# Graph layer: neighbour maximum, linear, ReLU, residual and normalisation

A Trainium2 kernel in raw Bass, and a series of changes to it. Each change is traced through the code, then its result is given.

The kernel walks the node tiles of 128 rows and aggregates, for each row, the features of its first neighbours by a maximum, then applies a linear map, ReLU, a residual and a normalisation. The sync block loads adjacency and feature tiles. The tensor and scalar blocks turn the adjacency signs into neighbour ranks through three shared ps_work banks, and pick matmuls against a three-part bf16 copy of the features fetch the first L neighbours of each group of GB 128-node blocks. The vector block extracts the remaining indices, gpsimd gathers those rows with G indirect DMAs per tile, and rows flagged in doubt are redone by a full gather in an If. Each engine runs its own software-pipelined loop with stages lagged by 0 to 9 tiles, and counting semaphores order every buffer and bank between engines.

## The inputs

The reference program's inputs, by name, type and shape:

~~~text
x: float32 [8, 2048, 256]
adj: int32 [8, 2048, 2048]
L0_gnn_W: float32 [512, 256]
L0_gnn_b: float32 [256]
~~~

## The kernel

This version passes the check below.

~~~python
from contextlib import ExitStack
import concourse.bass as bass
from concourse import mybir
from concourse.alu_op_type import AluOpType as ALU
P = 128
S = 25
MADE = 36
TOP = 32
U = 4
PEELED = 3
L = 2
GB = 1
G = 8
RG = -(-G // 8)
EPS = 1e-5
BIG = 3.0e38
CODE = 64
ECAP = 64
ACT = mybir.ActivationFunctionType
F32 = mybir.dt.float32
BF16 = mybir.dt.bfloat16
I32 = mybir.dt.int32
AX_X = mybir.AxisListType.X
AX_XY = mybir.AxisListType.XY
def build(nc: bass.Bass, x: bass.AP, adj: bass.AP, w: bass.AP, bias: bass.AP, out: bass.AP):
    B, N, C = x.shape
    OUT = w.shape[1]
    NT = B * N // P
    KB = N // P
    KC = C // P
    NQ = KB // 4
    W8 = P // 8
    NW = KB * W8
    NCH = L * KB // GB // 4
    TURNS = KB // U
    LAST = NT + 8
    x_rows = x.rearrange("b n c -> (b n) c")
    adj_rows = adj.rearrange("b n m -> (b n) m")
    out_rows = out.rearrange("b n c -> (b n) c")
    with ExitStack() as ctx:
        def sb(name, shape, dt=F32):
            return ctx.enter_context(nc.sbuf_tensor(name, shape, dt))
        def pb(name, shape, dt=F32):
            return ctx.enter_context(nc.psum_tensor(name, shape, dt))
        def sem(name):
            return ctx.enter_context(nc.semaphore(name))
        def sems(name, n):
            return [sem(f"{name}{k}") for k in range(n)]
        ident = sb("ident", [P, P])
        ident_h = sb("ident_h", [P, P], BF16)
        rank_all = sb("rank_all", [P, P], BF16)
        rank_kept = sb("rank_kept", [P, P], BF16)
        half = sb("half", [P, P], BF16)
        rank_bias = sb("rank_bias", [P, GB])
        left_of = sb("left_of", [P, KB, P], BF16)
        spread = sb("spread", [P, KB, P], BF16)
        in_all_row = sb("in_all_row", [P, 1], BF16)
        word_of = sb("word_of", [P, W8 + 1], BF16)
        key_base = sb("key_base", [P, KB, W8])
        bits = sb("bits", [P, 8], I32)
        idx_base = sb("idx_base", [P, NT])
        ones = sb("ones", [P, P])
        zeros = sb("zeros", [P, C])
        eps_sb = sb("eps_sb", [P, 1])
        kept_edge = sb("kept_edge", [P, 1])
        ecap_sb = sb("ecap_sb", [P, 1])
        w_sb = sb("w_sb", [P, 2 * KC, OUT])
        bias_sb = sb("bias_sb", [1, OUT])
        adj_sb = sb("adj_sb", [P, 2, N], I32)
        sign_sb = sb("sign_sb", [P, N], BF16)
        mask = sb("mask", [P, KB, P], BF16)
        left = sb("left", [P, P], BF16)
        kept = sb("kept", [P, KB, P], BF16)
        rank = sb("rank", [P, KB, P], BF16)
        pick = sb("pick", [P, 2, L, KB, P], BF16)
        rest = sb("rest", [P, KB, P], BF16)
        xp = sb("xp", [P, KB, 3, C], BF16)
        xp_next = sb("xp_next", [P, KB, 3, C], BF16)
        x_piece = sb("x_piece", [P, 2, C])
        left_over = sb("left_over", [P, C])
        x_sb = sb("x_sb", [P, U, C])
        key = sb("key", [P, KB, W8])
        words = sb("words", [P, 8 * RG])
        words_i = sb("words_i", [P, 8 * RG], I32)
        shifted = sb("shifted", [P, 8 * RG, 8], I32)
        word_place = sb("word_place", [P, 8 * RG], I32)
        cand = sb("cand", [P, 8 * RG, 8])
        found = sb("found", [P, 8 * RG])
        missing = sb("missing", [P, 8 * RG])
        idx = sb("idx", [P, 2, 8 * RG], I32)
        rows = sb("rows", [P, 2, G + NCH, C])
        crowded = sb("crowded", [P, 4])
        above = sb("above", [P, 4])
        row_max = sb("row_max", [P, C])
        least = sb("least", [P, 1])
        doubt = sb("doubt", [P, 2, U])
        again = sb("again", [1, 2], I32)
        agg = sb("agg", [P, U, C])
        score = sb("score", [P, N], I32)
        score_f = score[:].bitcast(F32)
        top = sb("top", [P, TOP])
        filled = sb("filled", [P, TOP])
        idx_all = sb("idx_all", [P, TOP], I32)
        floor = sb("floor", [P, 2])
        rows_all = sb("rows_all", [P, S, C])
        place = rows_all[:, 0:N // C, :].rearrange("p k c -> p (k c)")
        hT = sb("hT", [P, 2 * KC, P])
        z = sb("z", [P, 2, OUT])
        stats = sb("stats", [P, 6])
        mv = sb("mv", [P, 2, 2])
        std = sb("std", [P, 2])
        scale = sb("scale", [P, 2, 2])
        res = sb("res", [P, 2, OUT])
        ps_pick = [pb(f"ps_pick{k}", [P, 4, C]) for k in range(2)]
        ps_work = [pb(f"ps_work{k}", [P, 4 * P]) for k in range(3)]
        ORDER = ("mask0", "mask1", "hT", "row0", "row1", "row2", "row3", "group0", "group1", "group2", "group3", "y")
        bank = {name: ps_work[k % 3] for k, name in enumerate(ORDER)}
        ps_mask = [bank[f"mask{h}"][:].bitcast(BF16).rearrange("p (k r) -> p k r", k=8) for h in range(2)]
        ps_row = [bank[f"row{q}"][:].rearrange("p (k r) -> p k r", k=4) for q in range(NQ)]
        ps_group = [bank[f"group{q}"][:].rearrange("p (k r) -> p k r", k=4) for q in range(NQ)]
        ps_hT = bank["hT"][:].rearrange("p (k r) -> p k r", k=4)
        ps_y = bank["y"][:, 0:OUT]
        ps_misc = pb("ps_misc", [P, 512])
        n_words = KB * (W8 + 1)
        ps_words = ps_misc[:, 0:n_words].rearrange("p (k w) -> p k w", k=KB)
        ps_left = ps_misc[:, n_words:n_words + P]
        ps_count = ps_misc[:, n_words + P:n_words + P + 1]
        ps_again = ps_misc[0:1, n_words + P + 2:n_words + P + 2 + U]
        adj_in = sems("adj_in", 2)
        piece_in = sems("piece_in", 2)
        x_in = sems("x_in", U)
        w_in = sem("w_in")
        first_in = sem("first_in")
        rows_in = sems("rows_in", 2)
        out_done = sems("out_done", 2)
        constants = sem("constants")
        halves = sem("halves")
        sign_done = sem("sign_done")
        mask_t = sems("mask_t", 2)
        mask_done = sems("mask_done", 2)
        left_sum = sem("left_sum")
        left_done = sem("left_done")
        rank_sum = sems("rank_sum", NQ)
        kept_done = sems("kept_done", NQ)
        code_sum = sems("code_sum", NQ)
        rank_done = sems("rank_done", NQ)
        pick_done = sem("pick_done")
        words_sum = sem("words_sum")
        words_read = sem("words_read")
        chunk_done = sems("chunk_done", NCH)
        chunk_max = sems("chunk_max", NCH)
        zeroed = sem("zeroed")
        idx_ready = sem("idx_ready")
        gather_begun = sem("gather_begun")
        cut_begun = sem("cut_begun")
        redo_begun = sem("redo_begun")
        reduced = sem("reduced")
        doubt_ready = sem("doubt_ready")
        again_sum = sem("again_sum")
        again_ready = sem("again_ready")
        reviewed = sem("reviewed")
        all_adj_in = sem("all_adj_in")
        place_ready = sem("place_ready")
        all_idx_ready = sem("all_idx_ready")
        all_rows_in = sem("all_rows_in")
        all_reduced = sem("all_reduced")
        parts_done = sem("parts_done")
        xp_ready = sem("xp_ready")
        hT_sum = sem("hT_sum")
        hT_done = sem("hT_done")
        y_sum = sem("y_sum")
        residual_done = sem("residual_done")
        std_done = sem("std_done")
        scale_done = sem("scale_done")
        res_done = sem("res_done")
        dve_step = sem("dve_step")
        pool_step = sem("pool_step")
        block = ctx.enter_context(nc.Block())
        def steps(eng, step, last=LAST):
            for s in range(KB):
                step(s // U, s % U, None)
            with eng.Fori(1, B) as g:
                for u in range(U):
                    step(TURNS * g, u, g)
                with eng.Fori(1, TURNS) as k:
                    for u in range(U):
                        step(TURNS * g + k, u, None)
            for s in range(NT, last):
                step(s // U, s % U, None)
        def flat_steps(eng, step, last=LAST):
            for s in range(PEELED * U):
                step(s // U, s % U)
            with eng.Fori(PEELED, NT // U) as i:
                for u in range(U):
                    step(i, u)
            for s in range(NT, last):
                step(s // U, s % U)
        def lagged(i, u, lag):
            if isinstance(i, int):
                t = U * i + u - lag
                return divmod(t, U) if 0 <= t < NT else None
            return i + (u - lag) // U, (u - lag) % U
        def done(eng, sm, t, ago=0):
            if not isinstance(t, int) or t >= ago:
                eng.wait_ge(sm, t - ago + 1)
        def used(i, u):
            return U // 2 * i + u // 2
        @block.sync
        def _(sp):
            sp.dma_start(w_sb[:], w.rearrange("(k p) o -> p k o", p=P)).then_inc(w_in, 16)
            sp.dma_start(bias_sb[:], bias.rearrange("(a o) -> a o", a=1)).then_inc(w_in, 16)
            sp.dma_start(rows_all[:, 0:KB, :], x[0].rearrange("(k p) c -> p k c", p=P)).then_inc(first_in, 16)
            def load_adj(i, u):
                t, b = U * i + u, u % 2
                done(sp, sign_done, t, 2)
                sp.dma_start(adj_sb[:, b, :], adj_rows[bass.ds(t * P, P), :]).then_inc(adj_in[b], 16)
            def load_piece(i, u):
                t, b = U * i + u, u % 2
                done(sp, parts_done, t, 2)
                sp.dma_start(x_piece[:, b, :], x_rows[bass.ds((t + KB) * P, P), :]).then_inc(piece_in[b], 16)
            def load_x(i, u):
                t = U * i + u
                done(sp, residual_done, t, U)
                sp.dma_start(x_sb[:, u, :], x_rows[bass.ds(t * P, P), :]).then_inc(x_in[u], 16)
            def step(i, u, pieces=True):
                if lagged(i, u, 0):
                    load_adj(i, u)
                    if pieces:
                        load_piece(i, u)
                own = lagged(i, u, 6)
                if own:
                    load_x(*own)
            for s in range(PEELED * U):
                step(s // U, s % U)
            with sp.Fori(PEELED, NT // U - TURNS) as i:
                for u in range(U):
                    step(i, u)
            with sp.Fori(NT // U - TURNS, NT // U) as i:
                for u in range(U):
                    step(i, u, False)
            for s in range(NT, NT + 6):
                step(s // U, s % U, False)
        @block.gpsimd
        def _(pool):
            made = 0
            def then(ins):
                nonlocal made
                made += 1
                ins.then_inc(constants, 1)
                pool.wait_ge(constants, made)
            def select(ap, pattern, op, fill, base=0, cm=0):
                then(pool.affine_select(out=ap, in_=ap, pattern=pattern, compare_op=op, fill=fill, base=base,
                                        channel_multiplier=cm))
            for m in (ident, ident_h):
                then(pool.memset(m[:], 0.0))
                select(m[:], [[-1, P]], ALU.not_equal, 1.0, cm=1)
            for m, one, diag in ((rank_all, 1.0, 1.0 - 4 * CODE), (rank_kept, 0.5, 0.5 + CODE)):
                then(pool.memset(m[:], one))
                select(m[:], [[1, P]], ALU.is_ge, 0.0, cm=-1)
                select(m[:], [[-1, P]], ALU.not_equal, diag, cm=1)
            then(pool.memset(half[:], 0.5))
            then(pool.memset(left_of[:], 1.0))
            select(left_of[:], [[-1, KB], [1, P]], ALU.is_gt, 0.0)
            then(pool.memset(spread[:], -1.0))
            select(spread[:], [[-1, KB], [0, P]], ALU.is_equal, 0.0, cm=1)
            then(pool.memset(in_all_row[:], 1.0))
            select(in_all_row[:], [[0, 1]], ALU.is_equal, 0.0, base=-KB, cm=1)
            then(pool.memset(word_of[:, 0:W8], 0.0))
            then(pool.memset(word_of[:, W8:W8 + 1], 1.0))
            for k in range(8):
                select(word_of[:, 0:W8], [[-8, W8]], ALU.not_equal, float(2 ** k), base=-k, cm=1)
            for ap, pattern, base, cm in ((key_base[:], [[-256, NW]], 256 * NW, 0), (bits[:], [[1, 8]], 0, 0),
                                          (idx_base[:], [[N, B], [0, KB]], N, 0),
                                          (rank_bias[:], [[P, GB]], 1, 1)):
                then(pool.iota(ap, pattern=pattern, base=base, channel_multiplier=cm,
                               allow_small_or_imprecise_dtypes=True))
            for ap, value in ((ones[:], 1.0), (zeros[:], 0.0), (eps_sb[:], EPS), (ecap_sb[:], float(ECAP)),
                              (kept_edge[:], S - 4 * CODE - ECAP + 0.5)):
                then(pool.memset(ap, value))
            assert made == MADE, made
            def cut(i, u, k):
                t, b = U * i + u, u % 2
                n = 0
                def then(ins):
                    nonlocal n
                    n += 1
                    ins.then_inc(pool_step, 1)
                    pool.wait_ge(pool_step, n)
                pool.wait_ge(piece_in[b], 16 * (used(i, u) + 1))
                pool.sem_inc(cut_begun, 1)
                part = [xp_next[:, bass.ds(U * k + u, 1), q, :].rearrange("p a c -> p (a c)") for q in range(3)]
                then(pool.tensor_copy(part[0], x_piece[:, b, :]))
                then(pool.tensor_tensor(left_over[:], x_piece[:, b, :], part[0], ALU.subtract))
                then(pool.tensor_copy(part[1], left_over[:]))
                then(pool.tensor_tensor(left_over[:], left_over[:], part[1], ALU.subtract))
                then(pool.tensor_copy(part[2], left_over[:]))
                pool.sem_inc(parts_done, 1)
                pool.sem_clear(pool_step)
            def gather(i, u):
                t, b = U * i + u, u % 2
                done(pool, idx_ready, t)
                done(pool, zeroed, t)
                pool.sem_inc(gather_begun, 1)
                for k in range(G):
                    pool.indirect_dma_start(
                        out=rows[:, b, k, :], out_offset=None, in_=x_rows,
                        in_offset=bass.IndirectOffsetOnAxis(ap=idx[:, b, k:k + 1], axis=0),
                        bounds_check=B * N - 1, oob_is_err=False,
                    ).then_inc(rows_in[b], 16)
            def redo(i):
                pool.wait_ge(again_ready, i + 1)
                pool.sem_inc(redo_begun, 1)
                flag = pool.value_load(again[0:1, 0:1], min_val=0, max_val=U * P)
                with pool.If(flag > 0):
                    for u in range(U):
                        t = U * i + u
                        if u > 0:
                            pool.wait_ge(all_reduced, t)
                            pool.sem_inc(redo_begun, 1)
                        pool.iota(place, pattern=[[-1, N]], base=N, channel_multiplier=0,
                                  allow_small_or_imprecise_dtypes=True).then_inc(place_ready, 1)
                        pool.dma_start(score[:], adj_rows[bass.ds(t * P, P), :]).then_inc(all_adj_in, 16)
                        pool.wait_ge(all_idx_ready, t + 1)
                        pool.sem_inc(redo_begun, 1)
                        for k in range(S):
                            pool.indirect_dma_start(
                                out=rows_all[:, k, :], out_offset=None, in_=x_rows,
                                in_offset=bass.IndirectOffsetOnAxis(ap=idx_all[:, k:k + 1], axis=0),
                            ).then_inc(all_rows_in, 16)
                with pool.Else():
                    pool.inc_swdge_sem([all_adj_in], [16 * U])
                    pool.inc_swdge_sem([all_rows_in], [16 * S * U])
                pool.wait_ge(reviewed, i + 1)
            def step(i, u, k=None, g=0):
                if u == U - 1 and lagged(i, 0, U):
                    redo(i - 1)
                two = lagged(i, u, 2)
                if two:
                    gather(*two)
                if k is not None:
                    if u == 0:
                        pool.wait_ge(xp_ready, g + 1)
                    cut(i, u, k)
            for u in range(U):
                step(0, u, 0)
            with pool.Fori(1, TURNS) as k:
                for u in range(U):
                    step(k, u, k)
            with pool.Fori(1, B - 1) as g:
                with pool.Fori(0, TURNS) as k:
                    for u in range(U):
                        step(TURNS * g + k, u, k, g)
            with pool.Fori(NT // U - TURNS, NT // U) as i:
                for u in range(U):
                    step(i, u)
            for s in range(NT, LAST):
                step(s // U, s % U)
        @block.vector
        def _(dve):
            dve.wait_ge(constants, MADE)
            dve.tensor_scalar(rank_bias[:], rank_bias[:], 0.5, None, ALU.mult).then_inc(halves, 1)
            n = 0
            def then(ins):
                nonlocal n
                n += 1
                ins.then_inc(dve_step, 1)
                dve.wait_ge(dve_step, n)
            def fresh():
                nonlocal n
                dve.sem_clear(dve_step)
                n = 0
            first = rows_all[:, 0:KB, :]
            dve.wait_ge(first_in, 16)
            then(dve.tensor_copy(xp[:, :, 0, :], first))
            then(dve.tensor_tensor(first, first, xp[:, :, 0, :], ALU.subtract))
            then(dve.tensor_copy(xp[:, :, 1, :], first))
            then(dve.tensor_tensor(first, first, xp[:, :, 1, :], ALU.subtract))
            then(dve.tensor_copy(xp[:, :, 2, :], first))
            dve.sem_inc(xp_ready, 1)
            fresh()
            def new_parts(g):
                dve.wait_ge(parts_done, KB * g)
                dve.wait_ge(chunk_done[NCH - 1], KB * g)
                then(dve.tensor_copy(xp[:], xp_next[:]))
                dve.sem_inc(xp_ready, 1)
                fresh()
            def selects(i, u):
                t, b = U * i + u, u % 2
                done(dve, rank_done[NQ - 1], t)
                for q in range(L):
                    dve.tensor_scalar(pick[:, b, q, :, :], rank[:], float(CODE + 1 + q), None,
                                      ALU.is_equal).then_inc(dve_step, 1)
                dve.tensor_scalar(rest[:], rank[:], float(CODE + 1 + L), None, ALU.is_ge).then_inc(dve_step, 1)
                nonlocal n
                n += L + 1
                dve.wait_ge(dve_step, n)
                dve.sem_inc(pick_done, 1)
                fresh()
            def extract(i, u):
                t, b = U * i + u, u % 2
                done(dve, words_sum, t)
                then(dve.scalar_tensor_tensor(out=key[:], in0=ps_words[:, :, 0:W8], scalar=0.0, in1=key_base[:],
                                              op0=ALU.is_gt, op1=ALU.mult))
                then(dve.tensor_tensor(key[:], ps_words[:, :, 0:W8], key[:], ALU.add))
                then(dve.tensor_reduce(crowded[:, u:u + 1], ps_words[:, :, W8], AX_X, ALU.add))
                then(dve.tensor_scalar(above[:, u:u + 1], ps_count, float(ECAP - S) - 0.5, None, ALU.is_lt))
                dve.sem_inc(words_read, 1)
                for r in range(RG):
                    eight = words[:, 8 * r:8 * r + 8]
                    then(dve.max(out=eight, in_=key[:]))
                    if r < RG - 1:
                        then(dve.match_replace(out=key[:], in_to_replace=eight, in_values=key[:], imm_value=0.0))
                then(dve.tensor_copy(words_i[:], words[:]))
                shape = (P, 8 * RG, 8)
                then(dve.tensor_tensor(shifted[:], words_i[:].unsqueeze(2).broadcast_to(shape),
                                       bits[:].unsqueeze(1).broadcast_to(shape), ALU.logical_shift_right))
                then(dve.tensor_scalar(shifted[:], shifted[:], 1, None, ALU.bitwise_and))
                then(dve.tensor_scalar(word_place[:], words_i[:], 8, 3, ALU.logical_shift_right,
                                       ALU.logical_shift_left))
                then(dve.tensor_tensor(cand[:], word_place[:].unsqueeze(2).broadcast_to(shape),
                                       bits[:].unsqueeze(1).broadcast_to(shape), ALU.subtract))
                then(dve.tensor_tensor(cand[:], cand[:], shifted[:], ALU.mult))
                for r in range(RG):
                    eight = found[:, 8 * r:8 * r + 8]
                    then(dve.max(out=eight, in_=cand[:]))
                    if r < RG - 1:
                        then(dve.match_replace(out=cand[:], in_to_replace=eight, in_values=cand[:], imm_value=0.0))
                then(dve.tensor_scalar(missing[:], found[:], 0.0, -1.0e6, ALU.is_equal, ALU.mult))
                then(dve.scalar_tensor_tensor(out=found[:], in0=found[:], scalar=idx_base[:, bass.ds(t, 1)],
                                              in1=missing[:], op0=ALU.subtract, op1=ALU.add))
                then(dve.tensor_scalar(idx[:, b, :], found[:], -1.0, None, ALU.mult))
                dve.sem_inc(idx_ready, 1)
                fresh()
            def chunk(i, u, c):
                t, b = U * i + u, u % 2
                done(dve, chunk_done[c], t)
                dve.tensor_reduce(rows[:, b, G + c, :], ps_pick[c % 2][:].rearrange("p o c -> p c o"), AX_X,
                                  ALU.max).then_inc(chunk_max[c], 1)
            def reduce(i, u):
                t, b = U * i + u, u % 2
                dve.wait_ge(rows_in[b], 16 * G * (used(i, u) + 1))
                done(dve, chunk_max[NCH - 1], t)
                done(dve, hT_sum, t, U)
                then(dve.tensor_reduce(row_max[:], rows[:, b, :, :].rearrange("p k c -> p c k"), AX_X, ALU.max))
                dve.sem_inc(reduced, 1)
                then(dve.tensor_scalar(agg[:, u, :], row_max[:], 0.0, None, ALU.max, ALU.min, accum_out=least[:]))
                then(dve.tensor_scalar(crowded[:, u:u + 1], crowded[:, u:u + 1], G + 0.5, None, ALU.is_gt))
                then(dve.scalar_tensor_tensor(out=least[:], in0=least[:], scalar=0.0, in1=above[:, u:u + 1],
                                              op0=ALU.is_le, op1=ALU.mult))
                then(dve.tensor_tensor(doubt[:, 0, u:u + 1], least[:], crowded[:, u:u + 1], ALU.max))
                if u == U - 1:
                    dve.sem_inc(doubt_ready, 1)
                fresh()
            def redo(i, u):
                t = U * i + u
                dve.wait_ge(all_adj_in, 16 * (t + 1))
                dve.wait_ge(place_ready, t + 1)
                then(dve.scalar_tensor_tensor(out=score_f, in0=score[:], scalar=0.0, in1=place,
                                              op0=ALU.not_equal, op1=ALU.mult))
                for r in range(TOP // 8):
                    eight = top[:, 8 * r:8 * r + 8]
                    then(dve.max(out=eight, in_=score_f))
                    if r < TOP // 8 - 1:
                        then(dve.match_replace(out=score_f, in_to_replace=eight, in_values=score_f, imm_value=0.0))
                then(dve.scalar_tensor_tensor(out=filled[:], in0=top[:], scalar=0.0,
                                              in1=top[:, 0:1].broadcast_to((P, TOP)),
                                              op0=ALU.is_equal, op1=ALU.mult))
                then(dve.tensor_tensor(filled[:], filled[:], top[:], ALU.add))
                then(dve.tensor_scalar(filled[:], filled[:], 1.0, -1.0, ALU.max, ALU.mult))
                then(dve.tensor_scalar(floor[:, 0:1], top[:, S:S + 1], 0.0, -BIG, ALU.is_gt, ALU.mult))
                then(dve.tensor_scalar(floor[:, 1:2], top[:, 0:1], 0.0, BIG, ALU.is_gt, ALU.mult))
                then(dve.tensor_scalar(idx_all[:], filled[:], idx_base[:, bass.ds(t, 1)], None, ALU.add))
                dve.sem_inc(all_idx_ready, 1)
                dve.wait_ge(all_rows_in, 16 * S * (t + 1))
                then(dve.tensor_reduce(row_max[:], rows_all[:].rearrange("p k c -> p c k"), AX_X, ALU.max))
                dve.sem_inc(all_reduced, 1)
                then(dve.tensor_scalar(agg[:, u, :], row_max[:], floor[:, 0:1], floor[:, 1:2], ALU.max, ALU.min))
                fresh()
            def review(i):
                dve.wait_ge(again_sum, i + 1)
                then(dve.tensor_reduce(again[:, 0:1], ps_again, AX_X, ALU.max))
                dve.sem_inc(again_ready, 1)
                flag = dve.value_load(again[0:1, 0:1], min_val=0, max_val=U * P)
                fresh()
                with dve.If(flag > 0):
                    for u in range(U):
                        redo(i, u)
                with dve.Else():
                    dve.sem_inc(place_ready, U)
                    dve.sem_inc(all_idx_ready, U)
                    dve.sem_inc(all_reduced, U)
                dve.sem_inc(reviewed, 1)
            def residual(i, u):
                t, b = U * i + u, u % 2
                done(dve, y_sum, t)
                done(dve, res_done, t, 2)
                then(dve.scalar_tensor_tensor(out=z[:, b, :], in0=ps_y, scalar=0.0,
                                              in1=x_sb[:, u, :], op0=ALU.max, op1=ALU.add))
                then(dve.bn_stats(out=stats[:], in_=z[:, b, :]))
                then(dve.bn_aggr(out=mv[:, b, :], in_=stats[:]))
                dve.sem_inc(residual_done, 1)
                fresh()
            def scales(i, u):
                t, b = U * i + u, u % 2
                done(dve, std_done, t)
                then(dve.reciprocal(scale[:, b, 0:1], std[:, b:b + 1]))
                then(dve.scalar_tensor_tensor(out=scale[:, b, 1:2], in0=mv[:, b, 0:1], scalar=-1.0,
                                              in1=scale[:, b, 0:1], op0=ALU.mult, op1=ALU.mult))
                dve.sem_inc(scale_done, 1)
                fresh()
            def step(i, u, graph):
                one, two, three, eight = (lagged(i, u, k) for k in (1, 2, 3, 8))
                if graph is not None and u == 2:
                    new_parts(graph)
                if eight:
                    residual(*eight)
                if u == U - 1 and lagged(i, 0, U):
                    review(i - 1)
                if two:
                    extract(*two)
                    for c in range(NCH - 2):
                        chunk(*two, c)
                if one:
                    selects(*one)
                if two:
                    for c in range(NCH - 2, NCH):
                        chunk(*two, c)
                if three:
                    reduce(*three)
                if eight:
                    scales(*eight)
            steps(dve, step)
        @block.scalar
        def _(act):
            act.wait_ge(halves, 1)
            def signs(i, u):
                t, b = U * i + u, u % 2
                act.wait_ge(adj_in[b], 16 * (used(i, u) + 1))
                done(act, mask_t[1], t, 1)
                act.activation(sign_sb[:], adj_sb[:, b, :], ACT.Sign).then_inc(sign_done, 1)
            def masks(i, u):
                t = U * i + u
                if not isinstance(t, int) or t > 0:
                    act.wait_ge(rank_sum[NQ - 1], t)
                for h in range(2):
                    done(act, mask_t[h], t)
                    act.activation(mask[:, 8 * h:8 * h + 8, :], ps_mask[h], ACT.Square).then_inc(mask_done[h], 1)
            def lefts(i, u):
                t = U * i + u
                done(act, left_sum, t)
                act.activation(left[:], ps_left, ACT.Relu, scale=-1.0,
                               bias=ecap_sb[:, 0:1]).then_inc(left_done, 1)
            def keeps(i, u):
                t = U * i + u
                for q in range(NQ):
                    done(act, rank_sum[q], t)
                    if q == 0:
                        done(act, code_sum[NQ - 1], t, 1)
                    act.activation(kept[:, 4 * q:4 * q + 4, :], ps_row[q], ACT.Sign, scale=-1.0,
                                   bias=kept_edge[:, 0:1]).then_inc(kept_done[q], 1)
            def ranks(i, u):
                t = U * i + u
                for q in range(NQ):
                    done(act, code_sum[q], t)
                    if q == 0:
                        done(act, pick_done, t, 1)
                    for k in range(GB):
                        last = act.activation(rank[:, 4 * q + k:4 * q + 4:GB, :], ps_group[q][:, k::GB, :],
                                              ACT.Identity, bias=rank_bias[:, k:k + 1])
                        if k == GB - 1:
                            last.then_inc(rank_done[q], 1)
            def zero_rows(i, u):
                t, b = U * i + u, u % 2
                done(act, reduced, t, 2)
                act.activation(rows[:, b, 0:G, :], zeros[:].unsqueeze(1).broadcast_to((P, G, C)),
                               ACT.Copy).then_inc(zeroed, 1)
            def columns(i, u):
                t = U * i + u
                done(act, hT_sum, t)
                done(act, y_sum, t, 1)
                act.copy(hT[:], ps_hT).then_inc(hT_done, 1)
            def deviation(i, u):
                t, b = U * i + u, u % 2
                done(act, residual_done, t)
                act.activation(std[:, b:b + 1], mv[:, b, 1:2], ACT.Sqrt, bias=eps_sb[:, 0:1]).then_inc(std_done, 1)
            def normalise(i, u):
                t, b = U * i + u, u % 2
                done(act, scale_done, t)
                if not isinstance(i, int) or U * i + u >= 2:
                    act.wait_ge(out_done[b], 16 * used(i, u))
                act.activation(res[:, b, :], z[:, b, :], ACT.Identity, bias=scale[:, b, 1:2],
                               scale=scale[:, b, 0:1]).then_inc(res_done, 1)
                done(act, res_done, t)
                act.dma_start(out_rows[bass.ds(t * P, P), :], res[:, b, :]).then_inc(out_done[b], 16)
            def step(i, u):
                now, one, two, seven, eight, nine = (lagged(i, u, k) for k in (0, 1, 2, 7, 8, 9))
                if two:
                    zero_rows(*two)
                if one:
                    masks(*one)
                if eight:
                    deviation(*eight)
                if now:
                    signs(*now)
                if one:
                    lefts(*one)
                if seven:
                    columns(*seven)
                if one:
                    keeps(*one)
                    ranks(*one)
                if nine:
                    normalise(*nine)
            flat_steps(act, step, LAST + 1)
            for o in out_done:
                act.wait_ge(o, 16 * NT // 2)
        @block.tensor
        def _(pe):
            pe.wait_ge(constants, MADE)
            pe.wait_ge(w_in, 32)
            pe.wait_ge(xp_ready, 1)
            def flip(i, u):
                t = U * i + u
                done(pe, sign_done, t)
                for h in range(2):
                    done(pe, rank_done[2 + h], t, 1)
                    for k in range(8):
                        c = 8 * h + k
                        last = pe.transpose(ps_mask[h][:, k, :], sign_sb[:, c * P:(c + 1) * P], ident_h[:])
                    last.then_inc(mask_t[h], 1)
            def count_left(i, u):
                t = U * i + u
                done(pe, words_read, t, 1)
                for c in range(KB):
                    if c % 8 == 0:
                        done(pe, mask_done[c // 8], t)
                    last = pe.matmul(ps_left, left_of[:, c, :], mask[:, c, :], start=(c == 0), stop=(c == KB - 1))
                last.then_inc(left_sum, 1)
            def rank_in_row(i, u, q):
                t = U * i + u
                if q == 0:
                    done(pe, left_done, t)
                elif q == 2:
                    if not isinstance(t, int) or t >= 6:
                        pe.wait_ge(hT_done, t - 5)
                    else:
                        done(pe, rank_done[1], t, 1)
                elif q == 3:
                    done(pe, kept_done[0], t)
                pe.matmul(ps_row[q], rank_all[:], mask[:, 4 * q:4 * q + 4, :], start=True, stop=False)
                for k in range(4):
                    last = pe.matmul(ps_row[q][:, k, :], spread[:, 4 * q + k, :], left[:], start=False, stop=(k == 3))
                last.then_inc(rank_sum[q], 1)
            def rank_in_group(i, u, q):
                t = U * i + u
                done(pe, kept_done[q], t)
                if q < 3:
                    done(pe, kept_done[q + 1], t)
                else:
                    done(pe, rank_done[0], t)
                last = pe.matmul(ps_group[q], rank_kept[:], kept[:, 4 * q:4 * q + 4, :], start=True, stop=(GB == 1))
                for k in range(1, GB):
                    for j in range(k):
                        for m in range(0, 4, GB):
                            last = pe.matmul(ps_group[q][:, m + k, :], half[:], kept[:, 4 * q + m + j, :],
                                             start=False, stop=True)
                last.then_inc(code_sum[q], 1)
            def word_sums(i, u):
                t = U * i + u
                done(pe, pick_done, t)
                done(pe, left_done, t)
                for c in range(KB):
                    pe.matmul(ps_words[:, c, :], rest[:, c, :], word_of[:], start=True, stop=True)
                pe.matmul(ps_count, left[:], in_all_row[:], start=True, stop=True).then_inc(words_sum, 1)
            def picks(i, u, c):
                t, b = U * i + u, u % 2
                if c < 2:
                    done(pe, chunk_max[NCH - 2 + c], t, 1)
                else:
                    done(pe, chunk_max[c - 2], t)
                for o in range(4):
                    q, grp = divmod(4 * c + o, KB // GB)
                    for k in range(GB):
                        for part in range(3):
                            last = pe.matmul(ps_pick[c % 2][:, o, :], pick[:, b, q, GB * grp + k, :],
                                             xp[:, GB * grp + k, part, :], start=(k == 0 and part == 0),
                                             stop=(k == GB - 1 and part == 2))
                last.then_inc(chunk_done[c], 1)
            def doubts(i):
                pe.wait_ge(doubt_ready, i + 1)
                pe.matmul(ps_again, ones[:, 0:1], doubt[:, 0, :], start=True, stop=True).then_inc(again_sum, 1)
            def turn_h(i, u):
                t = U * i + u
                pe.wait_ge(x_in[u], 16 * (i + 1))
                if u == 0:
                    pe.wait_ge(reviewed, i + 1)
                done(pe, residual_done, t, 1)
                if isinstance(t, int) and t == 0:
                    pe.wait_ge(rank_done[1], 6)
                for c in range(KC):
                    pe.transpose(ps_hT[:, c, :], x_sb[:, u, c * P:(c + 1) * P], ident[:])
                for c in range(KC):
                    last = pe.transpose(ps_hT[:, KC + c, :], agg[:, u, c * P:(c + 1) * P], ident[:])
                last.then_inc(hT_sum, 1)
            def output(i, u):
                t = U * i + u
                done(pe, hT_done, t)
                if not isinstance(t, int) or t + 6 < NT:
                    pe.wait_ge(rank_done[1], t + 7)
                pe.matmul(ps_y, ones[0:1, :], bias_sb[:], start=True, stop=False)
                for c in range(2 * KC):
                    last = pe.matmul(ps_y, hT[:, c, :], w_sb[:, c, :], start=False, stop=(c == 2 * KC - 1))
                last.then_inc(y_sum, 1)
            def step(i, u, graph):
                one, two, seven = (lagged(i, u, k) for k in (1, 2, 7))
                if two:
                    if u == U - 1 and lagged(i, 0, U):
                        pe.wait_ge(again_ready, i)
                    word_sums(*two)
                if one:
                    flip(*one)
                if graph is not None and u == 2:
                    pe.wait_ge(xp_ready, graph + 1)
                for c in range(NCH):
                    eighth = 8 * c // NCH
                    if one and eighth == (0 if NCH < 8 else 1):
                        count_left(*one)
                    if seven and eighth == 2:
                        turn_h(*seven)
                    if one and eighth == (2 if NCH < 8 else 3):
                        rank_in_row(*one, 0)
                        rank_in_row(*one, 1)
                    if one and eighth == 4:
                        rank_in_row(*one, 2)
                        rank_in_row(*one, 3)
                        if NCH < 8:
                            rank_in_group(*one, 0)
                            rank_in_group(*one, 1)
                    if one and eighth == 5:
                        rank_in_group(*one, 0)
                        rank_in_group(*one, 1)
                    if one and eighth == 6:
                        rank_in_group(*one, 2)
                        rank_in_group(*one, 3)
                    if two:
                        picks(*two, c)
                if seven:
                    output(*seven)
                if u == 2 and lagged(i, 0, U):
                    doubts(i - 1)
            steps(pe, step)
_INS = ["x", "adj", "L0_gnn_W", "L0_gnn_b"]
def kernel(**inputs):
    import numpy as _np
    import concourse.bacc as _bacc
    from concourse import mybir as _mybir
    from concourse.bass_utils import run_bass_kernel_spmd as _run
    nc = _bacc.Bacc("TRN2", target_bir_lowering=False, num_devices=1)
    arrays, args = {}, []
    for name in _INS:
        a = _np.ascontiguousarray(inputs[name])
        arrays[f"in_{name}_dram"] = a
        args.append(nc.dram_tensor(f"in_{name}_dram", a.shape, _mybir.dt.from_np(a.dtype), kind="ExternalInput").ap())
    shape = tuple(inputs["x"].shape)
    args.append(nc.dram_tensor("out_0_dram", shape, _mybir.dt.float32, kind="ExternalOutput").ap())
    build(nc, *args)
    r = _run(nc, [arrays], core_ids=[0])
    return r.results[0]["out_0_dram"]
~~~

## The check

Each version is built for the chip and then run in the instruction-level simulator with its race detector on. The run must end, and the outputs must be finite and agree with the reference within bounds. A version can fail by a data race (a PSUM bank conflict among them), a semaphore race, a deadlock, NaN or inf, wrong values, a read of memory that it has not written, or a refusal by the build. The simulator fills memory that was never written with NaN and refuses most reads of bytes that still belong to an earlier tile.

## Change 1, to the kernel above

~~~diff
--- before.py
+++ after.py
@@ -10,7 +10,7 @@
 PEELED = 3
 L = 2
 GB = 1
-G = 8
+G = 10
 RG = -(-G // 8)
 EPS = 1e-5
 BIG = 3.0e38
@@ -52,7 +52,7 @@
         rank_kept = sb("rank_kept", [P, P], BF16)
         half = sb("half", [P, P], BF16)
         rank_bias = sb("rank_bias", [P, GB])
-        left_of = sb("left_of", [P, KB, P], BF16)
+        left_band = sb("left_band", [P, KB + P], BF16)
         spread = sb("spread", [P, KB, P], BF16)
         in_all_row = sb("in_all_row", [P, 1], BF16)
         word_of = sb("word_of", [P, W8 + 1], BF16)
@@ -60,7 +60,7 @@
         bits = sb("bits", [P, 8], I32)
         idx_base = sb("idx_base", [P, NT])
         ones = sb("ones", [P, P])
-        zeros = sb("zeros", [P, C])
+        zeros = sb("zeros", [P, 1])
         eps_sb = sb("eps_sb", [P, 1])
         kept_edge = sb("kept_edge", [P, 1])
         ecap_sb = sb("ecap_sb", [P, 1])
@@ -259,8 +259,8 @@
                 select(m[:], [[1, P]], ALU.is_ge, 0.0, cm=-1)
                 select(m[:], [[-1, P]], ALU.not_equal, diag, cm=1)
             then(pool.memset(half[:], 0.5))
-            then(pool.memset(left_of[:], 1.0))
-            select(left_of[:], [[-1, KB], [1, P]], ALU.is_gt, 0.0)
+            then(pool.memset(left_band[:, 0:KB + 1], 0.0))
+            then(pool.memset(left_band[:, KB + 1:KB + P], 1.0))
             then(pool.memset(spread[:], -1.0))
             select(spread[:], [[-1, KB], [0, P]], ALU.is_equal, 0.0, cm=1)
             then(pool.memset(in_all_row[:], 1.0))
@@ -572,7 +572,7 @@
             def zero_rows(i, u):
                 t, b = U * i + u, u % 2
                 done(act, reduced, t, 2)
-                act.activation(rows[:, b, 0:G, :], zeros[:].unsqueeze(1).broadcast_to((P, G, C)),
+                act.activation(rows[:, b, 0:G, :].rearrange("p k c -> p (k c)"), zeros[:].broadcast_to((P, G * C)),
                                ACT.Copy).then_inc(zeroed, 1)
             def columns(i, u):
                 t = U * i + u
@@ -634,7 +634,7 @@
                 for c in range(KB):
                     if c % 8 == 0:
                         done(pe, mask_done[c // 8], t)
-                    last = pe.matmul(ps_left, left_of[:, c, :], mask[:, c, :], start=(c == 0), stop=(c == KB - 1))
+                    last = pe.matmul(ps_left, left_band[:, KB - c:KB - c + P], mask[:, c, :], start=(c == 0), stop=(c == KB - 1))
                 last.then_inc(left_sum, 1)
             def rank_in_row(i, u, q):
                 t = U * i + u
~~~

The change raises G to 10, replaces left_of by slices of a narrower left_band, and has zero_rows broadcast a one-column zeros over a flattened view of rows. Two things are to be checked: whether left_band[:, KB - c:KB - c + P] holds the values of left_of[:, c, :] for every c, and whether the larger rows and the buffers sized by RG fit in SBUF with everything else.

`select(left_of[:], [[-1, KB], [1, P]], ALU.is_gt, 0.0)` kept a one where r - c > 0. With KB = 16 the two memsets set left_band columns 0 to 16 to 0 and 17 to 143 to 1, all 144 columns. Element r of the slice for c is column KB - c + r, which is 1 exactly when r > c. The slice for c = 0 ends at column 143 and that for c = 15 starts at column 1, so each stays inside. left_band still costs two `then` calls, and made stays 36.

With C = 256, rows grows by 4,096 bytes and RG = 2 adds 736, together 4,832. left_band takes 288 bytes for 4,096 and zeros 4 for 1,024, which gives back 4,828. All tensors but idx_base sum to 207,436 bytes. The Trainium skill's SBUF page leaves about 208 KiB, so 5,556 bytes remain for idx_base's 4 * NT and alignment, and before alignment the total is 4 bytes above that of the kernel that passes. With RG = 2, extract runs each max twice with a match_replace between, so found holds 16 candidates in order and gather reads the first ten. zero_rows repeats its one zero over G * C = 2,560 elements, and reduce's `16 * G` counts the ten gathers.

Verdict: it passes the check.

Result: the version passed the check.

## Change 2, to the kernel above

~~~diff
--- before.py
+++ after.py
@@ -550,13 +550,15 @@
                 done(act, left_sum, t)
                 act.activation(left[:], ps_left, ACT.Relu, scale=-1.0,
                                bias=ecap_sb[:, 0:1]).then_inc(left_done, 1)
+            def work(q):
+                return ps_work[(q + 1) % 2]
             def keeps(i, u):
                 t = U * i + u
                 for q in range(NQ):
                     done(act, rank_sum[q], t)
                     if q == 0:
                         done(act, code_sum[NQ - 1], t, 1)
-                    act.activation(kept[:, 4 * q:4 * q + 4, :], ps_row[q], ACT.Sign, scale=-1.0,
+                    act.activation(kept[:, 4 * q:4 * q + 4, :], work(q)[:], ACT.Sign, scale=-1.0,
                                    bias=kept_edge[:, 0:1]).then_inc(kept_done[q], 1)
             def ranks(i, u):
                 t = U * i + u
~~~

The change adds a helper work(q) to the scalar block and makes keeps read work(q)[:] in place of ps_row[q]. Two things are to be checked: whether work(q) names, for every q, the ps_work bank in which rank_in_row leaves the sums that rank_sum[q] announces, and whether the two-dimensional work(q)[:] is a valid input for the three-dimensional slice of kept.

ORDER gives row0 index 3, row1 index 4, row2 index 5 and row3 index 6, and `ps_work[k % 3]` puts them on ps_work 0, 1, 2 and 0. work(q) is `ps_work[(q + 1) % 2]`, which yields 1, 0, 1 and 0. For q = 0 keeps therefore waits on rank_sum[0], announced for ps_work[0], and reads ps_work[1], the bank of row1. The element counts agree: work(q)[:] has 512 contiguous elements per partition and the kept slice 4 * 128.

At t = 0 the tensor engine issues rank_in_row(0), whose last matmul raises rank_sum[0], then rank_in_row(1). No branch of that function waits for q = 1, so its five matmuls into ps_work[1] follow directly and raise only rank_sum[1]. keeps passes rank_sum[0] >= 1, skips the code_sum wait at t = 0, and reads ps_work[1] on all partitions while those matmuls write it. The Trainium skill's PSUM page says that two engines on one bank and quadrant are not arbitrated and need a semaphore. None orders this pair. Later, q = 1 and q = 2 also read sums of other rows.

Verdict: it fails with a data race.

Result: the version failed with a data race.

~~~text
PsumBankConflict: PSUM bank conflict (core 0): Activation READ(ps_work1) and the earlier PE WRITE(ps_work1) both use PSUM bank 5, partitions 0-31, and nothing orders them: the earlier instruction is PE instruction #42 and engine Activation is only synchronized with PE instructions through #37. Two engines may not access one 2048-byte PSUM bank within the same 32-partition quadrant at the same time, reads included and whether or not their bytes overlap (here partitions 0-127 on PE and 0-127 on Activation): the bank is one single-ported RAM per partition and the hardware does not arbitrate. On trn2 the NEFF runs to completion and NRT reports TRAINIUM_NC_ERROR_TYPE_PSUM_COLLISION (NRT_EXEC_COMPLETED_WITH_ERR, code 1004), a colliding read can return corrupted data and a colliding Activation or DVE write is mostly dropped; measured for every pairing of a PE write, an Activation read or write and a DVE read or write in one block, clean across quadrants and across banks. Order the two with a semaphore wait, or put them on different banks. (neuron-cc's scheduler fences such pairs, in a pass concourse does not run; Tile serializes the accesses to each PSUM bank.)
[cut]
~~~

## Change 3, to the kernel above

~~~diff
--- before.py
+++ after.py
@@ -349,7 +349,9 @@
             with pool.Fori(1, B - 1) as g:
                 with pool.Fori(0, TURNS) as k:
                     for u in range(U):
-                        step(TURNS * g + k, u, k, g)
+                        if u == 0:
+                            pool.wait_ge(xp_ready, g + 1)
+                        step(TURNS * g + k, u, k)
             with pool.Fori(NT // U - TURNS, NT // U) as i:
                 for u in range(U):
                     step(i, u)
@@ -478,7 +480,7 @@
                 fresh()
             def review(i):
                 dve.wait_ge(again_sum, i + 1)
-                then(dve.tensor_reduce(again[:, 0:1], ps_again, AX_X, ALU.max))
+                then(dve.tensor_reduce(again[:, 0:1], ps_again, AX_X, ALU.add))
                 dve.sem_inc(again_ready, 1)
                 flag = dve.value_load(again[0:1, 0:1], min_val=0, max_val=U * P)
                 fresh()
@@ -486,16 +488,18 @@
                     for u in range(U):
                         redo(i, u)
                 with dve.Else():
+                    dve.sem_inc(all_adj_in, 16 * U)
                     dve.sem_inc(place_ready, U)
                     dve.sem_inc(all_idx_ready, U)
+                    dve.sem_inc(all_rows_in, 16 * S * U)
                     dve.sem_inc(all_reduced, U)
                 dve.sem_inc(reviewed, 1)
             def residual(i, u):
                 t, b = U * i + u, u % 2
                 done(dve, y_sum, t)
                 done(dve, res_done, t, 2)
-                then(dve.scalar_tensor_tensor(out=z[:, b, :], in0=ps_y, scalar=0.0,
-                                              in1=x_sb[:, u, :], op0=ALU.max, op1=ALU.add))
+                then(dve.scalar_tensor_tensor(out=z[:, b, :], in0=ps_work[1][:].rearrange("p a b -> p (a b)")[:, 0:OUT],
+                                              scalar=0.0, in1=x_sb[:, u, :], op0=ALU.max, op1=ALU.add))
                 then(dve.bn_stats(out=stats[:], in_=z[:, b, :]))
                 then(dve.bn_aggr(out=mv[:, b, :], in_=stats[:]))
                 dve.sem_inc(residual_done, 1)
@@ -536,7 +540,7 @@
             def signs(i, u):
                 t, b = U * i + u, u % 2
                 act.wait_ge(adj_in[b], 16 * (used(i, u) + 1))
-                done(act, mask_t[1], t, 1)
+                done(act, mask_t[NQ - 1], t, 1)
                 act.activation(sign_sb[:], adj_sb[:, b, :], ACT.Sign).then_inc(sign_done, 1)
             def masks(i, u):
                 t = U * i + u
~~~

The change moves a pool wait on xp_ready, sums ps_again, adds semaphore increments to review's Else, reads ps_work[1] in residual, and indexes mask_t by NQ - 1 in signs. Two things are to be checked: whether mask_t[NQ - 1] exists and marks the end of flip's reads of sign_sb, and whether residual's rearranged ps_work[1] is a valid view of the bank that output writes through ps_y.

`mask_t = sems("mask_t", 2)` is a list of two, while KB = 16 makes NQ 4, so mask_t[NQ - 1] asks for index 3, which flip never increments and which does not exist. ps_work[1] is declared `[P, 4 * P]`, two dimensions, and "p a b -> p (a b)" needs three, so it gives no view. Each stops the build where it is traced: signs in the scalar block, printed after the vector block, and residual at s = 8, the first step where lagged(i, u, 8) is not None.

The vector block meets review earlier. At s = 7, i = 1 and u = 3, so `u == U - 1 and lagged(i, 0, U)` holds and review(0) is traced. Its `dve.tensor_reduce(again[:, 0:1], ps_again, AX_X, ALU.add)` sums four fp32 values into again, declared I32. A maximum only selects, but a sum accumulates, and by default the builder refuses an add reduction that does not accumulate in float32. The instruction is refused there. The Else's increments, which repeat those of pool's inc_swdge_sem, are a further fault that is never reached.

Verdict: the build refuses it.

Result: the version was refused by the build.

~~~text
ValueError: Not accumulating in float32! This might be a precision bug. Fix or silence `with nc.allow_low_precision(reason=...):`
  line 536, in _: steps(dve, step)
  line 181, in steps: step(s // U, s % U, None)
  line 522, in step: review(i - 1)
  line 483, in review: then(dve.tensor_reduce(again[:, 0:1], ps_again, AX_X, ALU.add))
~~~
